# A change to a kernel

A Trainium2 kernel in raw Bass. Each change is traced through the code before it is run; then its result is given, and at the end why.

## The inputs

From the reference program:

~~~python
kernel_name = 'mk_gnn_preln_d2_gnn_r8_1e7563'
~~~

The reference program's inputs, by name, type and shape:

~~~text
x: float32 [12500, 64]
src: int32 [200000]
dst: int32 [200000]
edge_attr_50: float32 [200000, 50]
L0_gnn_W1: float32 [64, 64]
L0_gnn_b1: float32 [64]
L0_gnn_W2: float32 [64, 64]
L0_gnn_b2: float32 [64]
L0_gnn_W3: float32 [64, 64]
L0_gnn_b3: float32 [64]
L1_gnn_W_pre: float32 [64, 64]
L1_gnn_b_pre: float32 [64]
L1_gnn_W_rad: float32 [64, 50]
L1_gnn_b_rad: float32 [64]
L1_gnn_W_post: float32 [64, 64]
L1_gnn_b_post: float32 [64]
~~~

## The kernel

This version passes the check below. Parts that the changes do not touch are left out, as marked.

~~~python
from contextlib import ExitStack, nullcontext
import concourse.bass as bass
import numpy as np
from concourse import mybir
F32 = mybir.dt.float32
BF16 = mybir.dt.bfloat16
# ... lines 7 to 12 stand in the diff
REDUCE = bass.bass_isa.ReduceOp
P = 128
NODES, EDGES, D, RADIAL = 12500, 200000, 64, 50
WINDOWS = -(-NODES // P)
LAST = NODES - (WINDOWS - 1) * P
PAD_NODES = WINDOWS * P
SPAN = 160
MORE = 128
SUMS = PAD_NODES + SPAN
BLOCK_TILES = 8
BLOCK = BLOCK_TILES * P
BLOCKS = -(-EDGES // BLOCK)
TILES = BLOCKS * BLOCK_TILES
SLOTS = 4
ROUNDS = BLOCKS // SLOTS
ROUND_TILES = SLOTS * BLOCK_TILES
GATHERED = 16 * BLOCK_TILES
GROUP = 7
GROUPS = WINDOWS // GROUP
# ... lines 32 to 50 stand in the diff
    return 2 * p + 1
POST = 2 * GCN_LAYERS + 1
def gnn_program(nc, x, src, dst, radial, W1, b1, W2, b2, W3, b3, W_pre, b_pre, W_rad, b_rad, W_post, b_post, out):
    ctx = ExitStack()
    with ctx:
        def sbuf(name, shape, dt=F32):
            return ctx.enter_context(nc.sbuf_tensor(name, shape, dt))
        def sem(name):
            return ctx.enter_context(nc.semaphore(name))
        def cut(buffer, at, n):
            return buffer[:, at:at + n]
# ... lines 62 to 64 left out
        row_i = sbuf("row_i", [P, TILES], I32)
        dst_rel = sbuf("dst_rel", [P, TILES])
# ... lines 67 to 79 stand in the diff
        ring = sbuf("ring", [P, 4 * TILES])
        src_i = cut(ring, 0, TILES).bitcast(I32)
        dst_i = cut(ring, TILES, TILES).bitcast(I32)
        dst_rem = cut(ring, 2 * TILES, TILES // 2).bitcast(BF16)
        dst_win = cut(ring, 3 * TILES, TILES // 2).bitcast(BF16)
        count_bytes = ring[:, :].rearrange("p (h n) -> p h n", h=2)
        count_ring = ring[:, :].bitcast(F8).rearrange("p (h q n) -> p h q n", h=2, n=P)
# ... lines 87 to 98 left out
        iota_block = cut(more_flat, 0, P).bitcast(BF16).rearrange("p (n k) -> p n k", n=P)
# ... lines 100 to 129 stand in the diff
        iota = sbuf("iota", [P, SPAN])
        iota16 = sbuf("iota16", [P, SPAN], BF16)
# ... lines 132 to 149 stand in the diff
        check = sbuf("check", [P, 2])
        mode_f = sbuf("mode_f", [1, 8])
        mode = sbuf("mode", [1, 8], I32)
        deg = sbuf("deg", [P, WINDOWS])
        root = sbuf("root", [P, WINDOWS])
        dinv = sbuf("dinv", [P, WINDOWS])
        mean = sbuf("mean", [P, WINDOWS])
# ... lines 157 to 166 left out
        ps = ctx.enter_context(nc.psum_tensor("ps", [P, 8, 512], F32))
        ps_sum = ps[:, 0:2, :]
        ps_filt = ps[:, 2:4, :]
        ps_dense = ps[:, 2:4, 0:3 * D]
        ps_z = ps[:, 4:6, :]
# ... lines 172 to 179 stand in the diff
        xs_loaded = sem("xs_loaded")
        radial_ones = sem("radial_ones")
        radial_loaded = [sem(f"radial_loaded{j}") for j in range(SLOTS)]
        gathered = [sem(f"gathered{j}") for j in range(SLOTS)]
        gather_turn = sem("gather_turn")
        sp_turn = sem("sp_turn")
        pe_turn = sem("pe_turn")
        act_turn = sem("act_turn")
        dve_turn = sem("dve_turn")
        consts_made = sem("consts_made")
        row_ready = sem("row_ready")
        block_range = sem("block_range")
        range_all = sem("range_all")
        step = sem("step")
        deg_hot = sem("deg_hot")
        deg_used = sem("deg_used")
# ... lines 196 to 206 stand in the diff
        check_ready = sem("check_ready")
# ... lines 208 to 225 left out
        dense_ready = sem("dense_ready")
        dense_summed = sem("dense_summed")
        dense_taken = sem("dense_taken")
# ... lines 229 to 289 left out
        def earlier(pair):
            return nc.s_assert_within(pair - 1, 0, PAIRS - 2, skip_runtime_bounds_check_because="pair is over 0")
# ... lines 292 to 316 left out
        def _(sp):
# ... lines 318 to 377 left out
            first = (GROUPS - 1) * GROUP
            sp.dma_start(out[first * P:(WINDOWS - 1) * P, :].rearrange("(w p) f -> p w f", p=P),
                         node[:, first:WINDOWS - 1, :]).then_inc(out_written, 16)
            sp.dma_start(out[(WINDOWS - 1) * P:NODES, :], node[0:LAST, WINDOWS - 1, :]).then_inc(out_written, 16)
            sp.wait_ge(out_written, 16 * (GROUPS + 1))
        @block.gpsimd
        def _(pool):
            nc.gpsimd.memset(xs[:, WINDOWS - 1, :], 0.0).then_inc(xs_cleared, 1)
# ... lines 386 to 411 stand in the diff
                    c = j * BLOCK_TILES + k
# ... lines 413 to 416 left out
            pool.wait_ge(table_written, 16 * GROUPS)
# ... lines 418 to 442 left out
        def _(act):
# ... lines 444 to 458 left out
            for h in range(2):
                act.sem_inc(counts_written[h], 16)
# ... lines 461 to 464 left out
            def stage_rows(at, i, j):
                nc.scalar.copy(row_stage[:, j * BLOCK_TILES:(j + 1) * BLOCK_TILES],
# ... lines 467 to 476 stand in the diff
            at = Pass(act, FUSED)
# ... lines 478 to 483 stand in the diff
                    act.wait_ge(found_kept, i * 2 + (h + 1))
                    act.wait_ge(dense_ready, i * 2 + (h + 1))
# ... lines 486 to 524 left out
        def _(dve):
            steps = [0]
            def then(ins):
                ins.then_inc(step, 1)
                steps[0] += 1
            def settle():
                dve.wait_ge(step, steps[0])
            def layernorm(n):
# ... lines 533 to 551 left out
                nc.vector.tensor_tensor(node[:, :, :], node[:, :, :], over_features(rstd[:, :]),
                                        ALU.mult).then_inc(h_ready, GROUPS)
            def one_hot(to, columns, tile0, rel):
                for k in range(BLOCK_TILES):
# ... lines 556 to 563 stand in the diff
                                               ALU.is_equal)
            def split_rows(at, i, j):
                whole = rows[:, j, :].rearrange("p (k f) -> p k f", f=D)
                high, middle = split_upper[j % 2][:, :, 0:D], split_upper[j % 2][:, :, D:]
                def after(k):
                    dve.wait_ge(split_step, at.turn(i, j) * 3 + k)
# ... lines 570 to 578 left out
            def add_sum(at, i, j, n):
                dve.wait_ge(summed, at.turn(i, j + 3))
                first = dve.value_load(base[0:1, bass.ds(at.block(i, j), 1)], min_val=0, max_val=NODES)
                to = sumT[0:n, bass.ds(first, SPAN)]
                dve.wait_ge(slot_free, at.turn(i, j + SLOTS))
                nc.vector.tensor_tensor(to, to, ps_sum[0:n, j % 2, 0:SPAN], ALU.add).then_inc(slot_free, 1)
# ... lines 585 to 603 left out
            def take_dense(p, i, h):
                dve.wait_ge(dense_ready, i * 2 + (p * HEAD + h + 3))
                nc.vector.tensor_reduce(dense_sum[:, h, :], ps_dense[:, h, :].rearrange("p (c f) -> p f c", c=3),
                                        AX.X, ALU.add).then_inc(dense_summed, 1)
                dve.wait_ge(dense_summed, i * 2 + (p * HEAD + h + 3))
                mine = node[:, bass.ds(i * 2 + h, 1), :].rearrange("p a f -> p (a f)")
                nc.vector.scalar_tensor_tensor(mine, dense_sum[:, h, :], 1.0 / UNIT, mine,
                                               ALU.mult, ALU.add).then_inc(dense_taken, 1)
# ... lines 612 to 665 left out
            def unclamp(done, at):
# ... lines 667 to 680 left out
                then_alone(nc.vector.tensor_single_scalar(more[:, :], span_i[:, :], MORE.bit_length() - 1,
                                                          ALU.logical_shift_right))
# ... lines 683 to 689 stand in the diff
            dve.wait_ge(loaded, 16 * N_LOADS)
            dve.wait_ge(consts_made, N_CONSTS)
# ... lines 692 to 696 left out
            then(nc.vector.tensor_single_scalar(row_i[:, :], dst_i, P - 1, ALU.bitwise_and))
# ... lines 698 to 717 stand in the diff
            then(nc.vector.tensor_reduce(pick[:, :], ident[:, :].rearrange("p (s n) -> p s n", n=SUB), AX.X, ALU.add))
            with dve.Fori(0, BLOCKS // 2) as b2:
                for a in range(2):
                    dve.wait_ge(deg_used, b2 * 2 + (a + 1))
# ... lines 722 to 731 stand in the diff
            then(nc.vector.tensor_copy(base[:, :], clamped[0:1, :]))
# ... lines 733 to 746 stand in the diff
            settle()
# ... lines 748 to 758 left out
            nc.vector.tensor_copy(mode[:, 0:2], mode_f[:, 0:2]).then_inc(tail_known, 1)
# ... lines 760 to 793 stand in the diff
            dve.wait_ge(check_ready, 1)
# ... lines 795 to 824 stand in the diff
            def project(p):
                settle()
                at = steps[0]
                def parts_of(g2, h, mine):
                    part = [parts[:, groups(g2 * 2 + h), c * D:(c + 1) * D] for c in range(3)]
                    def after(k):
                        dve.wait_ge(step, g2 * 8 + (at + h * 4 + k))
# ... lines 832 to 840 left out
                with dve.Fori(0, GROUPS // 2) as g2:
                    for h in range(2):
                        mine = node[:, groups(g2 * 2 + h), :]
                        z = z_of(PROJECT(p), g2, h)
                        if p < GCN_LAYERS:
                            nc.vector.tensor_tensor(mine, z, over_features(dinv[:, groups(g2 * 2 + h)]),
                                                    ALU.mult).then_inc(z_used, 1)
                            parts_of(g2, h, mine)
                        else:
                            nc.vector.tensor_tensor(mine, z, over_windows(bias[:, B_PRE, :], GROUP),
                                                    ALU.add).then_inc(z_used, 1)
                if p < GCN_LAYERS:
# ... lines 853 to 877 stand in the diff
                nc.vector.tensor_tensor(found[:, :], found[:, :], found_ring[:, h, :], ALU.add).then_inc(found_kept, 1)
# ... lines 879 to 905 stand in the diff
                with dve.If(at.rounds > PAIRS):
# ... lines 907 to 913 left out
            count = dve.alloc_register("dve_count")
            dve.reg_mov(count, 1)
            dve.sem_inc(split_ready, 1)
            dve.sem_inc(found_kept, 2)
# ... lines 918 to 939 stand in the diff
            then(nc.vector.tensor_scalar(mode_f[:, 4:5], all_found, float(PAIRS), None, ALU.mult))
# ... lines 941 to 1007 left out
        def _(pe):
# ... lines 1009 to 1027 left out
            def product(to, j, mats, messages):
                for k in range(BLOCK_TILES):
                    of = msg[:, j % 2, k * D:(k + 1) * D] if messages else rows[:, j, k * D:(k + 1) * D]
                    s = nc.tensor.matmul(to, of, mats[:, k, :], start=(k == 0), stop=(k == BLOCK_TILES - 1))
                return s
            def product_split(to, j):
                for k in range(BLOCK_TILES):
                    mat = onehot16[:, j % 2, k, :]
                    nc.tensor.matmul(to, split_upper[j % 2][:, k, :], mat, start=(k == 0), stop=False,
                                     skip_group_check=True)
                    s = nc.tensor.matmul(to[0:D, :], split_low[j % 2][:, k, :], mat, start=False,
                                         stop=(k == BLOCK_TILES - 1), skip_group_check=True)
# ... lines 1040 to 1046 stand in the diff
                                         start=(q == 0), stop=(q == WINDOWS - 1))
                d.then_inc(dense_ready, 1)
# ... lines 1049 to 1067 left out
            def edge_pass(p):
# ... lines 1069 to 1096 left out
                                dense_turn(pe, pair_next, at.pairs, dense, j % 2, j % 2 == 1)
# ... lines 1098 to 1107 stand in the diff
            def deg_block(b, a, first, last):
# ... lines 1109 to 1118 left out
            deg_block(BLOCKS - 2, 0, False, False)
# ... lines 1120 to 1197 stand in the diff
                            whole_block(at, i, j, ps_more_fused[j % 2])
            count = pe.alloc_register("pe_count")
# ... lines 1200 to 1202 left out
            pe.wait_ge(z_used, (PROJECT(0) + 1) * GROUPS + 2)
# ... lines 1204 to 1210 stand in the diff
                if p:
# ... lines 1212 to 1252 left out
~~~

## The check

Each version is built for the chip and then run in the instruction-level simulator with its race detector on. The run must end, and the outputs must be finite and agree with the reference within bounds. A version can fail by a data race, a semaphore race, a deadlock, NaN or inf, wrong values, a read of memory that it has not written, or a refusal by the build. The simulator fills memory that was never written with NaN and refuses most reads of bytes that still belong to an earlier tile.

## Change 1, to the kernel above

~~~diff
--- before.py
+++ after.py
@@ -7,6 +7,7 @@
 F16 = mybir.dt.float16
 F8 = mybir.dt.float8e4
 I32 = mybir.dt.int32
+I16 = mybir.dt.int16
 ALU = mybir.AluOpType
 ACT = mybir.ActivationFunctionType
 AX = mybir.AxisListType
@@ -32,19 +33,27 @@
 HEAD = 50
 HEAD_NODES = HEAD * P
 PAIRS = HEAD // 2
-SUB = 8
-SETS = 4
-STRIDE = 1024
-TURNS = P // SUB
+SUB = 4
+PER_EVICT = 2
+TURNS = P // (SUB * PER_EVICT)
+TURNS_A_CHUNK = TURNS // 2
+CHUNK = TURNS_A_CHUNK * PER_EVICT
 SUBS = HEAD * P // SUB
+CHUNKS = SUBS // CHUNK
 JOINT = SUB * WINDOWS
-MAIN = 2
-EXTRA = 1
+KEYS = 5
+KEY_COLUMNS = KEYS * P
+TILE_ROW = JOINT + KEY_COLUMNS + P
+TILE_RING = 8
+RING_WORDS = TILE_RING * TILE_ROW // 2
+QUIET_TURNS = 2
+DENSE_STEP = WINDOWS // (TURNS - QUIET_TURNS)
 UNIT = 16
 GCN_LAYERS = 3
 PASSES = GCN_LAYERS + 1
 EPS = 1e-5
-assert BLOCKS % SLOTS == 0 and SUB * WINDOWS <= STRIDE and (P // SUB) % SETS == 0 and WINDOWS % GROUP == 0 and GROUPS % 2 == 0 and HEAD % 2 == 0 and P // SUB // SETS == 4
+assert BLOCKS % SLOTS == 0 and JOINT <= 512 and WINDOWS % GROUP == 0 and GROUPS % 2 == 0 and HEAD % 2 == 0
+assert DENSE_STEP * (TURNS - QUIET_TURNS) == WINDOWS and RING_WORDS + TILES <= HEAD_NODES and TILE_RING & (TILE_RING - 1) == 0
 def PROJECT(p):
     return 2 * p
 def COLLECT(p):
@@ -67,13 +76,10 @@
         row_stage = sbuf("row_stage", [P, ROUND_TILES], I32)
         node = sbuf("node", [P, WINDOWS, D])
         sumT = sbuf("sumT", [P, SUMS])
-        joint_flat = sumT[:, 0:HEAD_NODES].bitcast(F16)
-        joint_main = [[joint_flat[:, k * JOINT:(k + 1) * JOINT] for k in range(a * MAIN, (a + 1) * MAIN)]
-                      for a in range(SETS)]
-        joint_extra = [[joint_flat[:, k * JOINT:(k + 1) * JOINT]
-                        for k in range(SETS * MAIN + a * EXTRA, SETS * MAIN + (a + 1) * EXTRA)] for a in range(2)]
-        joint_of = sumT[:, (SETS * MAIN + 2 * EXTRA) * JOINT // 2:(SETS * MAIN + 2 * EXTRA) * JOINT // 2 + TILES]
-        src_rem = sbuf("src_rem", [P, TILES], F16)
+        tile_words = sumT[:, 0:RING_WORDS]
+        tile_ring = tile_words.bitcast(F16)
+        joint_of = sumT[:, RING_WORDS:RING_WORDS + TILES]
+        key_of = sbuf("key_of", [P, TILES])
         wide = sbuf("wide", [P, WINDOWS * 3 * D // 2])
         xs = cut(wide, 0, WINDOWS * D).rearrange("p (w f) -> p w f", f=D)
         parts = wide[:, :].bitcast(BF16).rearrange("p (w n) -> p w n", n=3 * D)
@@ -100,30 +106,30 @@
         rel_more = sbuf("rel_more", [P, BLOCK_TILES])
         rows_flat = sbuf("rows_flat", [P, SLOTS * BLOCK_TILES * D])
         rows = rows_flat[:, :].rearrange("p (j n) -> p j n", j=SLOTS)
-        sub_start = sbuf("sub_start", [P, SUBS])
         msg_flat = sbuf("msg_flat", [P, 2 * BLOCK_TILES * D])
         msg = msg_flat[:, :].rearrange("p (a n) -> p a n", a=2)
         split = [words.bitcast(BF16) for words in (cut(hot, BLOCK_TILES * (SPAN + D), BLOCK_TILES * 3 * D // 2),
                                                    cut(msg_flat, 0, BLOCK_TILES * 3 * D // 2))]
         split_upper = [s[:, 0:BLOCK_TILES * 2 * D].rearrange("p (k n) -> p k n", n=2 * D) for s in split]
         split_low = [s[:, BLOCK_TILES * 2 * D:].rearrange("p (k n) -> p k n", n=D) for s in split]
-        range_p = cut(msg_flat, 0, 2 * BLOCKS)
-        range_p1 = cut(msg_flat, 2 * BLOCKS, 2 * BLOCKS)
+        clamped = cut(msg_flat, 0, BLOCKS)
+        lowest = cut(msg_flat, BLOCKS, BLOCKS)
+        highest = cut(msg_flat, 2 * BLOCKS, BLOCKS)
+        unordered = cut(msg_flat, 3 * BLOCKS, 1)
         stage_fn = sbuf("stage_fn", [P, 2, GROUP * P])
         stage_flat = stage_fn[:, :, :].rearrange("p h n -> p (h n)")
-        src_main = [cut(stage_flat, a * MAIN * P // 2, MAIN * P // 2).bitcast(F16).rearrange("p (n k) -> p n k", n=P)
-                    for a in range(SETS)]
-        src_extra = [cut(stage_flat, (SETS * MAIN + a * EXTRA) * P // 2, EXTRA * P // 2).bitcast(F16).rearrange(
-            "p (n k) -> p n k", n=P) for a in range(2)]
-        hots_end = (SETS * MAIN + 2 * EXTRA) * P // 2
-        iota_main = cut(stage_flat, hots_end, P * MAIN // 2).bitcast(F16).rearrange("p (n k) -> p n k", n=P)
-        iota_joint = cut(stage_flat, hots_end + P * MAIN // 2, JOINT // 2).bitcast(F16)
+        iota_tile = cut(stage_flat, 0, KEY_COLUMNS // 2).bitcast(F16)
         dst_lo = sumT[:, 0:TILES].bitcast(I32)
         dst_hi = sumT[:, TILES:2 * TILES].bitcast(I32)
-        sub_count = sumT[0:1, 0:SUBS]
-        sub_end = sumT[0:1, SUBS:2 * SUBS]
-        sub_tmp = sumT[0:1, 2 * SUBS:3 * SUBS]
-        sub_i = sumT[0:1, 3 * SUBS:4 * SUBS].bitcast(I32)
+        tile_most = sumT[:, HEAD_NODES:HEAD_NODES + TILES]
+        tile_least = sumT[:, HEAD_NODES + TILES:HEAD_NODES + 2 * TILES]
+        tile_minus = sumT[:, HEAD_NODES + 2 * TILES:HEAD_NODES + 3 * TILES]
+        tile_base = dst_lo
+        sub_count = sumT[0:1, HEAD_NODES:HEAD_NODES + SUBS]
+        sub_end = sumT[0:1, HEAD_NODES + SUBS:HEAD_NODES + 2 * SUBS]
+        sub_tmp = sumT[0:1, HEAD_NODES + 2 * SUBS:HEAD_NODES + 3 * SUBS]
+        sub_first = sumT[0:1, 0:SUBS].bitcast(I32)
+        sub_last = sumT[0:1, SUBS:2 * SUBS].bitcast(I32)
         tmp = sbuf("tmp", [P, GROUP, D])
         base_f = tmp[:, :, :].rearrange("p w f -> p (w f)")[0:1, 0:BLOCKS]
         iota_i = tmp[:, :, :].rearrange("p w f -> p (w f)").bitcast(I32)
@@ -132,18 +138,18 @@
         ident = sbuf("ident", [P, P])
         both_halves = sbuf("both_halves", [P, D])
         pick = sbuf("pick", [P, P // SUB])
+        ordered = sbuf("ordered", [P, 1])
         start = sbuf("start", [P, WINDOWS])
         one = sbuf("one", [P, 1])
         span_f = sbuf("span_f", [1, BLOCKS])
-        block_no = sumT[0:1, 4 * SUBS:4 * SUBS + BLOCKS]
-        block_min = sumT[0:1, 4 * SUBS + BLOCKS:4 * SUBS + 2 * BLOCKS]
+        block_no = sumT[0:1, 2 * TILES:2 * TILES + BLOCKS]
+        block_min = sumT[0:1, 2 * TILES + BLOCKS:2 * TILES + 2 * BLOCKS]
         base_shift = sbuf("base_shift", [P, BLOCKS])
         span_i = sbuf("span_i", [1, BLOCKS], I32)
         base = sbuf("base", [1, BLOCKS], I32)
         more = sbuf("more", [1, BLOCKS], I32)
-        sub_table = sbuf("sub_table", [1, 2 * (SUBS + SETS)], I32)
-        by_sets = sub_table[:, 0:2 * SUBS].rearrange("a (s two k) -> a s two k", two=2, k=SETS)
-        sub_tile, sub_more = by_sets[:, :, 0, :], by_sets[:, :, 1, :]
+        sub_steps = sbuf("sub_steps", [1, SUBS + CHUNK], I16)
+        chunk_steps = sbuf("chunk_steps", [1, CHUNKS + SLOTS], I32)
         found = sbuf("found", [P, TURNS])
         found_ring = sbuf("found_ring", [P, 2, TURNS])
         check_p = sbuf("check_p", [P, 2])
@@ -172,8 +178,9 @@
         ps_more = ps[:, 4, 0:MORE]
         ps_t = [ps[:, a:a + 2, :].rearrange("p a n -> p (a n)") for a in (6, 2)]
         ps_deg = ps[:, 0, 0:WINDOWS]
-        ps_sub = ps[0:1, 4:6, 0:P // SUB // 2 * HEAD]
-        ps_count = [ps[:, 4 + 2 * a:6 + 2 * a, 0:JOINT // 2] for a in range(2)]
+        ps_sub = ps[0:1, 4:8, 0:P // SUB // 4 * HEAD]
+        ps_count = [ps[:, 4 + 2 * a:6 + 2 * a, 0:JOINT] for a in range(2)]
+        ps_mark = ps[:, 2, 508:512]
         ps_more_fused = [ps[:, a, 2 * MORE:3 * MORE] for a in range(2)]
         loaded = sem("loaded")
         xs_cleared = sem("xs_cleared")
@@ -196,11 +203,10 @@
         deg_ready = sem("deg_ready")
         sub_counted = sem("sub_counted")
         sub_ready = sem("sub_ready")
-        main_ready = sem("main_ready")
-        main_used = sem("main_used")
-        extra_ready = [sem(f"extra_ready{a}") for a in range(2)]
-        extra_used = [sem(f"extra_used{a}") for a in range(2)]
-        turns_made = sem("turns_made")
+        tile_ready = sem("tile_ready")
+        tile_done = sem("tile_done")
+        counted = sem("counted")
+        ring_cleared = sem("ring_cleared")
         sub_copied = sem("sub_copied")
         counts_written = [sem(f"counts_written{h}") for h in range(2)]
         found_kept = sem("found_kept")
@@ -386,26 +392,27 @@
             nc.gpsimd.memset(ident[:, :], 0.0).then_inc(consts_made, 1)
             nc.gpsimd.memset(one[:, :], 1.0).then_inc(consts_made, 1)
             nc.gpsimd.memset(found[:, :], 0.0).then_inc(consts_made, 1)
-            nc.gpsimd.memset(sub_table[:, 2 * SUBS:], 0).then_inc(consts_made, 1)
+            nc.gpsimd.memset(sub_steps[:, SUBS:], 0).then_inc(consts_made, 1)
+            nc.gpsimd.memset(chunk_steps[:, CHUNKS:], 0).then_inc(consts_made, 1)
             nc.gpsimd.iota(iota_i[:, 0:SPAN], pattern=[[1, SPAN]], base=0, channel_multiplier=0).then_inc(consts_made, 1)
             nc.gpsimd.iota(iota_i[:, SPAN:SPAN + WINDOWS], pattern=[[MORE, WINDOWS]], base=SPAN,
                            channel_multiplier=0).then_inc(consts_made, 1)
             nc.gpsimd.iota(iota_block, pattern=[[1, P], [0, 2]], base=0, channel_multiplier=0,
-                           allow_small_or_imprecise_dtypes=True).then_inc(consts_made, 1)
-            nc.gpsimd.iota(sub_start[:, :], pattern=[[STRIDE, SUBS]], base=0, channel_multiplier=0,
                            allow_small_or_imprecise_dtypes=True).then_inc(consts_made, 1)
             nc.gpsimd.iota(block_no, pattern=[[1, BLOCKS]], base=0, channel_multiplier=0,
                            allow_small_or_imprecise_dtypes=True).then_inc(consts_made, 1)
             pool.wait_ge(consts_made, N_CONSTS - 1)
             nc.gpsimd.affine_select(out=ident[:, :], in_=ident[:, :], compare_op=ALU.not_equal, fill=1.0,
                                     base=0, pattern=[[-1, P]], channel_multiplier=1).then_inc(consts_made, 1)
-            pool.wait_ge(block_range, 2)
-            nc.gpsimd.partition_all_reduce(range_p1, range_p, P, REDUCE.max).then_inc(range_all, 1)
+            pool.wait_ge(block_range, 1)
+            nc.gpsimd.partition_all_reduce(tile_most, dst_rel[:, :], P, REDUCE.max).then_inc(range_all, 1)
+            nc.gpsimd.partition_all_reduce(tile_least, tile_minus, P, REDUCE.max).then_inc(range_all, 1)
             pool.wait_ge(z_used, (PROJECT(0) + 1) * GROUPS + 2)
-            nc.gpsimd.iota(iota_joint, pattern=[[1, JOINT]], base=0, channel_multiplier=0,
-                           allow_small_or_imprecise_dtypes=True).then_inc(turns_made, 1)
-            nc.gpsimd.iota(iota_main, pattern=[[1, P], [0, MAIN]], base=0, channel_multiplier=0,
-                           allow_small_or_imprecise_dtypes=True).then_inc(turns_made, 1)
+            nc.gpsimd.iota(iota_tile, pattern=[[1, KEY_COLUMNS]], base=0, channel_multiplier=0,
+                           allow_small_or_imprecise_dtypes=True).then_inc(ring_cleared, 1)
+            pool.wait_ge(sub_ready, 1)
+            nc.gpsimd.memset(tile_words, 0.0).then_inc(ring_cleared, 1)
+            nc.gpsimd.memset(count_bytes[:, 1, :], 0.0).then_inc(ring_cleared, 1)
             def gather(at, i, j):
                 pool.sem_inc(gather_turn, 1)
                 for k in range(BLOCK_TILES):
@@ -467,10 +474,11 @@
                                row_i[:, bass.ds(at.round(i) * ROUND_TILES + j * BLOCK_TILES, BLOCK_TILES)]
                                ).then_inc(rows_staged, 1)
             def evict(i, h, t):
-                act.wait_ge(main_used, i * (2 * TURNS) + (h * TURNS + t + 1 + SETS))
+                act.wait_ge(counted, i * (2 * TURNS) + (h * TURNS + t + 1))
                 act.sem_inc(act_turn, 1)
                 of = ps_count[t % 2].rearrange("p a (q d) -> p a q d", d=SUB)
-                to = count_ring[:, h, :, t * SUB:(t + 1) * SUB].rearrange("p (a q) d -> p a q d", a=2)
+                to = count_ring[:, h, :, t * (SUB * PER_EVICT):(t + 1) * (SUB * PER_EVICT)].rearrange(
+                    "p q (a d) -> p a q d", a=PER_EVICT)
                 nc.scalar.activation(to, of, ACT.Identity, scale=float(UNIT), saturate=True,
                                      accum_out=found_ring[:, h, t:t + 1]).then_inc(sub_copied, 1)
             act.wait_ge(tail_known, 1)
@@ -478,6 +486,7 @@
             for j in range(SLOTS):
                 stage_rows(at, 0, j)
             act.wait_ge(consts_made, N_CONSTS)
+            act.wait_ge(ring_cleared, 3)
             with act.Fori(0, PAIRS) as i:
                 for h in range(2):
                     act.wait_ge(counts_written[h], i * 16 + 16)
@@ -556,8 +565,6 @@
                     one = nc.vector.tensor_scalar(to[:, k, :], columns, rel[:, bass.ds(tile0 + k, 1)], None,
                                                   ALU.is_equal)
                 return one
-            def tile_hots(to, columns, of):
-                return nc.vector.tensor_tensor(to, columns, of.unsqueeze(1).to_broadcast(to.shape), ALU.is_equal)
             def pair_hots(to, columns, of):
                 return nc.vector.tensor_tensor(to, columns.unsqueeze(1).to_broadcast(to.shape),
                                                of.rearrange("p (m k) -> p m k", k=2).unsqueeze(2).to_broadcast(to.shape),
@@ -683,7 +690,7 @@
                 then_alone(nc.vector.memset(base_shift[:, :], 0.0))
                 dve.drain()
             dve.sem_inc(slot_free, SLOTS)
-            dve.sem_inc(dense_taken, 2)
+            dve.sem_inc(dense_taken, 3)
             dve.sem_inc(dense_summed, 2)
             dve.sem_inc(z_used, 2)
             dve.sem_inc(out_ready, 1)
@@ -698,20 +705,18 @@
             then(nc.vector.tensor_single_scalar(dst_lo, dst_i, SUB - 1, ALU.bitwise_and))
             then(nc.vector.tensor_single_scalar(dst_hi, dst_i, SUB.bit_length() - 1, ALU.logical_shift_right))
             settle()
+            nc.vector.tensor_scalar(tile_minus, dst_rel[:, :], -1.0, None, ALU.mult).then_inc(block_range, 1)
             then(nc.vector.tensor_copy(dst_rem, row_i[:, :]))
-            then(nc.vector.scalar_tensor_tensor(joint_of, dst_hi, float(STRIDE), dst_lo, ALU.mult, ALU.add))
             then(nc.vector.tensor_single_scalar(dst_i, dst_i, 7, ALU.logical_shift_right))
             settle()
             then(nc.vector.tensor_copy(dst_win, dst_i))
             by_block = dst_rel[:, :].rearrange("p (b k) -> p b k", k=BLOCK_TILES)
-            nc.vector.tensor_reduce(range_p[:, 0:BLOCKS], by_block, AX.X, ALU.min, negate=True).then_inc(block_range, 1)
-            nc.vector.tensor_reduce(range_p[:, BLOCKS:], by_block, AX.X, ALU.max).then_inc(block_range, 1)
             settle()
             then(nc.vector.tensor_single_scalar(row_i[:, :], src_i, P - 1, ALU.bitwise_and))
             then(nc.vector.tensor_single_scalar(dst_i, src_i, 7, ALU.logical_shift_right))
             settle()
-            then(nc.vector.tensor_copy(src_rem[:, :], row_i[:, :]))
-            then(nc.vector.scalar_tensor_tensor(joint_of, dst_i, float(SUB), joint_of, ALU.mult, ALU.add))
+            then(nc.vector.scalar_tensor_tensor(key_of[:, :], dst_hi, float(P), row_i[:, :], ALU.mult, ALU.add))
+            then(nc.vector.scalar_tensor_tensor(joint_of, dst_i, float(SUB), dst_lo, ALU.mult, ALU.add))
             settle()
             nc.vector.scalar_tensor_tensor(row_i[:, :], row_i[:, :], float(WINDOWS), dst_i,
                                            ALU.mult, ALU.add).then_inc(row_ready, 1)
@@ -722,10 +727,21 @@
                     tiles = bass.ds(b2 * (2 * BLOCK_TILES) + a * BLOCK_TILES, BLOCK_TILES)
                     pair_hots(rem_hot[:, a, :, :, :], iota_block, dst_rem[:, tiles])
                     pair_hots(win_hot[:, a, :, :, :], iota_block[:, 0:WINDOWS, :], dst_win[:, tiles]).then_inc(deg_hot, 1)
-            dve.wait_ge(range_all, 1)
-            then(nc.vector.tensor_scalar(range_p1[:, 0:BLOCKS], range_p1[:, 0:BLOCKS], -1.0, None, ALU.mult))
-            settle()
-            lowest, clamped = range_p1[:, 0:BLOCKS], range_p[:, 0:BLOCKS]
+            dve.wait_ge(range_all, 2)
+            then(nc.vector.tensor_reduce(highest, tile_most.rearrange("p (b k) -> p b k", k=BLOCK_TILES), AX.X, ALU.max))
+            then(nc.vector.tensor_reduce(lowest, tile_least.rearrange("p (b k) -> p b k", k=BLOCK_TILES), AX.X, ALU.max,
+                                         negate=True))
+            then(nc.vector.tensor_tensor(tile_minus[:, 0:TILES - 1], tile_most[:, 0:TILES - 1], tile_least[:, 1:TILES],
+                                         ALU.add))
+            then(nc.vector.tensor_copy(tile_base, tile_most))
+            settle()
+            then(nc.vector.tensor_reduce(unordered, tile_minus[:, 0:TILES - 1], AX.X, ALU.max))
+            then(nc.vector.tensor_single_scalar(tile_base, tile_base, SUB.bit_length() - 1, ALU.logical_shift_right))
+            settle()
+            then(nc.vector.tensor_scalar(ordered[:, :], unordered, 0.0, None, ALU.is_le))
+            then(nc.vector.scalar_tensor_tensor(key_of[:, 1:TILES], tile_base[:, 0:TILES - 1], -float(P),
+                                                key_of[:, 1:TILES], ALU.mult, ALU.add))
+            settle()
             then(nc.vector.tensor_scalar(clamped, lowest, float(HEAD_NODES), None, ALU.max))
             settle()
             then(nc.vector.tensor_tensor(base_shift[:, :], clamped, lowest, ALU.subtract))
@@ -733,14 +749,14 @@
             then(nc.vector.tensor_tensor(by_block, by_block,
                                          clamped.unsqueeze(2).to_broadcast((P, BLOCKS, BLOCK_TILES)),
                                          ALU.subtract))
-            then(nc.vector.tensor_tensor(span_f[:, :], range_p1[0:1, BLOCKS:], clamped[0:1, :], ALU.subtract))
+            then(nc.vector.tensor_tensor(span_f[:, :], highest[0:1, :], clamped[0:1, :], ALU.subtract))
             settle()
             then(nc.vector.tensor_scalar(block_min, span_f[:, :], float(MORE - SPAN), 0.0, ALU.add, ALU.max))
             settle()
             then(nc.vector.tensor_copy(span_i[:, :], block_min))
             settle()
             then(nc.vector.tensor_single_scalar(more[:, :], span_i[:, :], MORE.bit_length() - 1, ALU.logical_shift_right))
-            then(nc.vector.tensor_scalar(block_min, range_p1[0:1, BLOCKS:], float(HEAD_NODES), float(4 * BLOCKS),
+            then(nc.vector.tensor_scalar(block_min, highest[0:1, :], float(HEAD_NODES), float(4 * BLOCKS),
                                          ALU.is_lt, ALU.mult))
             settle()
             then(nc.vector.tensor_tensor(block_min, block_min, block_no, ALU.add))
@@ -760,34 +776,26 @@
             dve.wait_ge(deg_used, BLOCKS + 2)
             nc.vector.tensor_copy(deg[:, :], ps_deg).then_inc(deg_ready, 1)
             dve.wait_ge(sub_counted, 1)
-            then(nc.vector.tensor_copy(sub_count.rearrange("a (w b s) -> a b s w", b=2, s=P // SUB // 2),
+            then(nc.vector.tensor_copy(sub_count.rearrange("a (w b s) -> a b s w", b=4, s=P // SUB // 4),
                                        ps_sub.rearrange("a b (s w) -> a b s w", w=HEAD)))
             settle()
             then(nc.vector.memset(sub_tmp, 0.0))
             settle()
             then(nc.vector.tensor_tensor_scan(sub_end, sub_count, sub_tmp, 0.0, ALU.add, ALU.add))
             settle()
-            def sets_of(subs):
-                return subs.rearrange("a (s k) -> a s k", k=SETS)
-            def shifted(to, of):
-                then(nc.vector.tensor_copy(sub_i, of))
-                settle()
-                then(nc.vector.tensor_single_scalar(to, sets_of(sub_i), 7, ALU.logical_shift_right))
-                settle()
             then(nc.vector.tensor_tensor(sub_tmp, sub_end, sub_count, ALU.subtract))
-            settle()
-            shifted(sub_tile, sub_tmp)
-            then(nc.vector.tensor_scalar(sub_tmp, sub_end, -1.0, 0.0, ALU.add, ALU.max))
-            settle()
-            shifted(sub_more, sub_tmp)
-            then(nc.vector.tensor_tensor(sets_of(sub_tmp), sub_more, sub_tile, ALU.subtract))
-            settle()
-            then(nc.vector.tensor_scalar(sub_tmp, sub_tmp, float(1 - MAIN + EXTRA - 1), 0.0, ALU.add, ALU.max))
-            settle()
-            then(nc.vector.tensor_copy(sub_i, sub_tmp))
-            settle()
-            nc.vector.tensor_single_scalar(sub_more, sets_of(sub_i), EXTRA.bit_length() - 1,
-                                           ALU.logical_shift_right).then_inc(sub_ready, 1)
+            then(nc.vector.tensor_copy(sub_last, sub_end))
+            settle()
+            then(nc.vector.tensor_copy(sub_first, sub_tmp))
+            then(nc.vector.tensor_single_scalar(sub_last, sub_last, 7, ALU.logical_shift_right))
+            settle()
+            then(nc.vector.tensor_single_scalar(sub_first, sub_first, 7, ALU.logical_shift_right))
+            settle()
+            by_chunk = [subs.rearrange("a (c s) -> a c s", s=CHUNK) for subs in (sub_first, sub_last)]
+            then(nc.vector.tensor_tensor(chunk_steps[:, 0:CHUNKS], by_chunk[1][:, :, CHUNK - 1], by_chunk[0][:, :, 0],
+                                         ALU.subtract))
+            nc.vector.tensor_tensor(sub_steps[:, 0:SUBS], sub_last, sub_first, ALU.subtract).then_inc(sub_ready, 1)
+            settle()
             dve.wait_ge(sub_ready, 1)
             then(nc.vector.memset(sumT[:, HEAD_NODES:], 0.0))
             nc.vector.tensor_reduce(check_p[:, 1:2], deg[:, 0:HEAD], AX.X, ALU.add).then_inc(check_ready, 1)
@@ -795,30 +803,23 @@
             nc.vector.tensor_scalar(deg[:, :], deg[:, :], 1.0, None, ALU.add).then_inc(root_wanted, 1)
             dve.wait_ge(root_ready, 1)
             then(nc.vector.reciprocal(dinv[:, :], root[:, :]))
-            extra_turn = [dve.alloc_register(f"dve_extra{a}") for a in range(2)]
-            for turn in extra_turn:
-                dve.reg_mov(turn, 1)
-            def joint_hot(to, sub, t):
-                return nc.vector.tensor_scalar(to, iota_joint, sub_start[:, bass.ds(sub, 1)], joint_of[:, bass.ds(t, 1)],
-                                               ALU.add, ALU.is_equal)
-            def extra_hots(a, sub, t):
-                turn = dve.snap(extra_turn[a], min_val=1, max_val=1 << 16)
-                dve.wait_ge(extra_used[a], turn)
-                tile_hots(src_extra[a], iota_main[:, :, 0:EXTRA], src_rem[:, bass.ds(t, EXTRA)])
-                for k in range(EXTRA):
-                    made = joint_hot(joint_extra[a][k], sub, t + k)
-                made.then_inc(extra_ready[a], 1)
-                dve.reg_add(extra_turn[a], extra_turn[a], 1)
-            def extra_tile(t0, step):
-                return nc.s_assert_within(
-                    t0 + step * EXTRA + MAIN, 0, TILES - EXTRA,
-                    skip_runtime_bounds_check_because="an edge of the head lies in the tile, and the last "
-                                                      "EXTRA tiles hold none")
-            def counted(value, top):
-                return nc.s_assert_within(dve.snap(value), 0, top,
-                                          skip_runtime_bounds_check_because="it was made from a count of edges")
-            tile_regs = [dve.alloc_register(f"dve_tile{a}") for a in range(SETS)]
-            more_regs = [dve.alloc_register(f"dve_more{a}") for a in range(SETS)]
+            tile = dve.alloc_register("dve_tile")
+            dve.reg_mov(tile, 0)
+            steps_regs = [dve.alloc_register(f"dve_steps{j}") for j in range(SLOTS)]
+            def make_tile():
+                t = dve.snap(tile, min_val=0, max_val=TILES - 1)
+                row = (t & (TILE_RING - 1)) * TILE_ROW
+                dve.wait_ge(tile_done, t + 1)
+                nc.vector.tensor_scalar(tile_ring[:, bass.ds(row, JOINT)], iota_tile[:, 0:JOINT], joint_of[:, bass.ds(t, 1)],
+                                        None, ALU.is_equal)
+                nc.vector.tensor_scalar(tile_ring[:, bass.ds(row + JOINT, KEY_COLUMNS)], iota_tile, key_of[:, bass.ds(t, 1)],
+                                        None, ALU.is_equal).then_inc(tile_ready, 1)
+                dve.reg_add(tile, tile, 1)
+            def chunk_tiles(j):
+                n = dve.snap(steps_regs[j], min_val=0, max_val=TILES - 1)
+                with dve.If(n > 0):
+                    with dve.Fori(0, n):
+                        make_tile()
             def z_of(s, g2, h):
                 dve.wait_ge(z_ready, g2 * 2 + (s * GROUPS + h + 1))
                 return ps_z[:, h, 0:GROUP * D].rearrange("p (w f) -> p w f", f=D)
@@ -853,25 +854,6 @@
                     steps[0] += 4 * GROUPS
                     settle()
                     dve.drain().then_inc(parts_ready, 1)
-            def subs(s4):
-                for a in range(SETS):
-                    sub = s4 * SETS + a
-                    t0 = counted(tile_regs[a], EDGES // P)
-                    n = counted(more_regs[a], TILES // EXTRA)
-                    if a == SETS - 1:
-                        dve.load(tile_regs + more_regs, sub_table[0:1, bass.ds((s4 + 1) * (2 * SETS), 2 * SETS)])
-                    dve.wait_ge(main_used, s4 * SETS + (a + 1))
-                    tile_hots(src_main[a], iota_main, src_rem[:, bass.ds(t0, MAIN)])
-                    for k in range(MAIN):
-                        made = joint_hot(joint_main[a][k], sub, t0 + k)
-                    made.then_inc(main_ready, 1)
-                    with dve.If(n > 0):
-                        with dve.If(n > 1):
-                            with dve.Fori(0, n >> 1) as m2:
-                                for b in range(2):
-                                    extra_hots(b, sub, extra_tile(t0, m2 * 2 + b))
-                        with dve.If((n & 1) > 0):
-                            extra_hots(0, sub, extra_tile(t0, n - 1))
             def keep_found(i, h):
                 dve.wait_ge(sub_copied, i * (2 * TURNS) + ((h + 1) * TURNS + 2))
                 dve.wait_ge(found_kept, i * 2 + (h + 2))
@@ -879,27 +861,30 @@
             def build_and_first_layer():
                 dve.wait_ge(table_written, 16 * GROUPS)
                 at = Pass(dve, FUSED)
+                make_tile()
                 with dve.Fori(0, PAIRS) as i:
+                    dve.load(steps_regs, chunk_steps[0:1, bass.ds(i * SLOTS, SLOTS)])
                     for j in range(SLOTS):
-                        h = j // 2
-                        for q in range(2):
-                            subs(i * (2 * P // SUB // SETS) + (j * 2 + q))
-                        if j == 0:
-                            with dve.If(i > 0):
-                                last = earlier(i)
-                                take_dense(0, last, 0)
-                                keep_found(last, 1)
-                                with dve.If(last < at.rounds):
-                                    add_sum(at, last, SLOTS - 1, D)
-                        if j == 2:
-                            with dve.If(i > 0):
-                                take_dense(0, earlier(i), 1)
-                            keep_found(i, 0)
+                        chunk_tiles(j)
                         with dve.If(i < at.rounds):
                             whole_block(at, i, j)
                             if j:
                                 add_sum(at, i, j - 1, D)
                             add_more(at, i, j, ps_more_fused[j % 2])
+                        if j == 0:
+                            with dve.If(i > 0):
+                                last = earlier(i)
+                                keep_found(last, 1)
+                                with dve.If(last < at.rounds):
+                                    add_sum(at, last, SLOTS - 1, D)
+                        if j == 1:
+                            with dve.If(i > 0):
+                                take_dense(0, earlier(i), 0)
+                        if j == 2:
+                            keep_found(i, 0)
+                        if j == 3:
+                            with dve.If(i > 0):
+                                take_dense(0, earlier(i), 1)
                 keep_found(PAIRS - 1, 1)
                 with dve.If(at.rounds > PAIRS - 1):
                     add_sum(at, PAIRS - 1, SLOTS - 1, D)
@@ -918,22 +903,23 @@
             layernorm(2)
             project(0)
             dve.wait_ge(sub_ready, 1)
-            dve.wait_ge(turns_made, 2)
-            dve.load(tile_regs + more_regs, sub_table[0:1, 0:2 * SETS])
+            dve.wait_ge(ring_cleared, 3)
             build_and_first_layer()
-            dve.wait_ge(sub_copied, SUBS + 2)
+            dve.wait_ge(sub_copied, HEAD * TURNS + 2)
             dve.wait_ge(found_kept, HEAD + 2)
             nc.vector.tensor_reduce(check_p[:, 0:1], found[:, :], AX.X, ALU.add).then_inc(check_ready, 1)
-            dve.wait_ge(main_used, SUBS + SETS)
+            dve.wait_ge(counted, HEAD * TURNS)
             then(nc.vector.memset(sumT[:, 0:HEAD_NODES], 0.0))
             take_dense(0, PAIRS - 1, 0)
             take_dense(0, PAIRS - 1, 1)
             settle()
-            dve.wait_ge(dense_taken, HEAD + 2)
+            dve.wait_ge(dense_taken, HEAD + 3)
             dve.wait_ge(check_all, 1)
             then(nc.vector.tensor_scalar(mean[:, 1:2], check[:, 1:2], float(UNIT), None, ALU.mult))
             settle()
             then(nc.vector.tensor_tensor(mean[:, 2:3], check[:, 0:1], mean[:, 1:2], ALU.is_equal))
+            settle()
+            then(nc.vector.tensor_tensor(mean[:, 2:3], mean[:, 2:3], ordered[:, :], ALU.mult))
             settle()
             all_found = mean[0:1, 2:3]
             then(nc.vector.tensor_tensor(mode_f[:, 2:3], mode_f[:, 0:1], all_found, ALU.mult))
@@ -1040,7 +1026,7 @@
                 return s
             def dense_window(p, i, h):
                 pe.wait_ge(counts_loaded[h], i * 16 + (16 * (p - 1) * PAIRS + 16))
-                pe.wait_ge(dense_taken, i * 2 + (p * HEAD + h + 1))
+                pe.wait_ge(dense_taken, i * 2 + (p * HEAD + h + 2))
                 pe.sem_inc(pe_turn, 1)
                 for q in range(WINDOWS):
                     d = nc.tensor.matmul(ps_dense[:, h, :], count_ring[:, h, q, :], parts[:, q, :],
@@ -1098,10 +1084,8 @@
                 if with_dense:
                     dense_rest(pe, at.pairs, pair_next, dense)
             pe.sem_inc(deg_used, 2)
-            pe.sem_inc(dense_ready, 2)
-            pe.sem_inc(main_used, SETS)
-            for a in range(2):
-                pe.sem_inc(extra_used[a], 1)
+            pe.sem_inc(dense_ready, 1)
+            pe.sem_inc(tile_done, TILE_RING)
             pe.sem_inc(summed, 2)
             pe.wait_ge(loaded, 16 * N_LOADS)
             pe.wait_ge(consts_made, N_CONSTS)
@@ -1120,78 +1104,71 @@
             deg_block(BLOCKS - 1, 1, False, True)
             pe.wait_ge(deg_ready, 1)
             for s in range(P // SUB):
-                at = s % (P // SUB // 2) * HEAD
-                n = nc.tensor.matmul(ps_sub[:, s // (P // SUB // 2), at:at + HEAD], pick[:, s:s + 1], deg[:, 0:HEAD],
+                at = s % (P // SUB // 4) * HEAD
+                n = nc.tensor.matmul(ps_sub[:, s // (P // SUB // 4), at:at + HEAD], pick[:, s:s + 1], deg[:, 0:HEAD],
                                      start=True, stop=True)
             n.then_inc(sub_counted, 1)
-            extra_turn = [pe.alloc_register(f"pe_extra{a}") for a in range(2)]
-            for turn in extra_turn:
-                pe.reg_mov(turn, 1)
-            def joint_tile(to, sources, joint, k, first):
-                for c in range(2):
-                    m = nc.tensor.matmul(to[:, c, :], sources[:, :, k], joint[k][:, c * (JOINT // 2):(c + 1) * (JOINT // 2)],
-                                         start=first, stop=True, skip_group_check=not first)
-                return m
-            cuts = [0, WINDOWS // 2, WINDOWS]
-            def dense_part(i, h, part):
-                if part == 0:
-                    pe.wait_ge(sub_copied, i * (2 * TURNS) + ((h + 1) * TURNS + 2))
-                    pe.wait_ge(dense_taken, i * 2 + (h + 1))
-                    pe.sem_inc(pe_turn, 1)
-                for q in range(cuts[part], cuts[part + 1]):
+            tile, row, key = (pe.alloc_register(name) for name in ("pe_tile", "pe_row", "pe_key"))
+            pe.reg_mov(tile, 0)
+            pe.reg_mov(row, 0)
+            pe.reg_mov(key, JOINT - P)
+            steps_regs = [pe.alloc_register(f"pe_steps{a}") for a in range(CHUNK)]
+            def tile_product(to, at, key_at, first):
+                return nc.tensor.matmul(to, tile_ring[:, bass.ds(at + key_at, P)], tile_ring[:, bass.ds(at, JOINT)],
+                                        start=first, stop=True, skip_group_check=not first)
+            def sub_product(to, steps):
+                pe.reg_alu(key, key, P, ALU.add)
+                pe.reg_alu(key, key, JOINT + KEY_COLUMNS, ALU.min)
+                tile_product(to, pe.snap(row, min_val=0, max_val=(TILE_RING - 1) * TILE_ROW),
+                             pe.snap(key, min_val=JOINT, max_val=JOINT + KEY_COLUMNS), True)
+                n = pe.snap(steps, min_val=0, max_val=TILES - 1)
+                with pe.If(n > 0):
+                    with pe.Fori(0, n):
+                        pe.reg_add(tile, tile, 1)
+                        t = pe.snap(tile, min_val=1, max_val=TILES - 1)
+                        at = pe.snap((t & (TILE_RING - 1)) * TILE_ROW)
+                        pe.wait_ge(tile_ready, t + 1)
+                        tile_product(to, at, JOINT, False).then_inc(tile_done, 1)
+                        pe.reg_mov(row, at)
+                        pe.reg_mov(key, JOINT)
+            def dense_step(i, h, part):
+                for q in range(part * DENSE_STEP, (part + 1) * DENSE_STEP):
                     d = nc.tensor.matmul(ps_dense[:, h, :], count_ring[:, h, q, :], parts[:, q, :],
                                          start=(q == 0), stop=(q == WINDOWS - 1))
-                if part == 1:
-                    d.then_inc(dense_ready, 1)
-            def extra_tiles(to, a):
-                pe.wait_ge(extra_ready[a], pe.snap(extra_turn[a]))
-                for k in range(EXTRA):
-                    m = joint_tile(to, src_extra[a], joint_extra[a], k, False)
-                m.then_inc(extra_used[a], 1)
-                pe.reg_add(extra_turn[a], extra_turn[a], 1)
-            more_regs = [pe.alloc_register(f"pe_more{a}") for a in range(SETS)]
-            def subs(s4):
-                for a in range(SETS):
-                    n = nc.s_assert_within(pe.snap(more_regs[a]), 0, TILES // EXTRA,
-                                           skip_runtime_bounds_check_because="it was made from a count of edges")
-                    if a == SETS - 1:
-                        pe.load(more_regs, sub_table[0:1, bass.ds((s4 + 1) * (2 * SETS) + SETS, SETS)])
-                    to = ps_count[a % 2]
-                    def main_begins():
-                        pe.wait_ge(sub_copied, s4 * SETS + (a + 1))
-                        pe.wait_ge(main_ready, s4 * SETS + (a + 1))
-                        pe.sem_inc(pe_turn, 1)
-                        for k in range(MAIN - 1):
-                            joint_tile(to, src_main[a], joint_main[a], k, k == 0)
-                    def main_ends():
-                        joint_tile(to, src_main[a], joint_main[a], MAIN - 1, False).then_inc(main_used, 1)
-                    with pe.If(n > 0):
-                        main_begins()
-                        with pe.If(n > 1):
-                            with pe.Fori(0, n >> 1):
-                                for b in range(2):
-                                    extra_tiles(to, b)
-                        with pe.If((n & 1) > 0):
-                            extra_tiles(to, 0)
-                        main_ends()
-                    with pe.Else():
-                        main_begins()
-                        main_ends()
+                    if q == part * DENSE_STEP:
+                        d.then_inc(counted, 1)
+                    if q == WINDOWS - 1:
+                        d.then_inc(dense_ready, 1)
+            def mark():
+                nc.tensor.matmul(ps_mark, iota16[:, 0:P], iota16[:, 0:4], start=True, stop=True).then_inc(counted, 1)
             def build_and_first_layer():
                 at = Pass(pe, FUSED)
+                pe.wait_ge(tile_ready, 1)
                 with pe.Fori(0, PAIRS) as i:
                     for j in range(SLOTS):
-                        with pe.Fori(0, 2) as q:
-                            subs(i * (2 * P // SUB // SETS) + j * 2 + q)
-                        if j < 2:
-                            with pe.If(i > 0):
-                                dense_part(earlier(i), 1, j)
-                        else:
-                            dense_part(i, 0, j - 2)
+                        h = j // 2
+                        pe.load(steps_regs, sub_steps[0:1, bass.ds((i * SLOTS + j) * CHUNK, CHUNK)])
+                        for u in range(TURNS_A_CHUNK):
+                            turn = j % 2 * TURNS_A_CHUNK + u
+                            pe.wait_ge(sub_copied, i * (2 * TURNS) + (h * TURNS + turn + 1))
+                            for a in range(PER_EVICT):
+                                sub_product(ps_count[turn % 2][:, a, :], steps_regs[u * PER_EVICT + a])
+                            if turn < QUIET_TURNS:
+                                mark()
+                                continue
+                            if turn == QUIET_TURNS:
+                                pe.wait_ge(sub_copied, i * (2 * TURNS) + (h * TURNS + 2))
+                                pe.wait_ge(dense_taken, i * 2 + (h + 1))
+                                pe.sem_inc(pe_turn, 1)
+                            dense_step(i, 1 - h, turn - QUIET_TURNS)
                         with pe.If(i < at.rounds):
                             whole_block(at, i, j, ps_more_fused[j % 2])
-                for part in range(2):
-                    dense_part(PAIRS - 1, 1, part)
+                pe.wait_ge(sub_copied, HEAD * TURNS + 2)
+                pe.wait_ge(dense_taken, HEAD + 1)
+                for q in range(WINDOWS):
+                    d = nc.tensor.matmul(ps_dense[:, 1, :], count_ring[:, 1, q, :], parts[:, q, :],
+                                         start=(q == 0), stop=(q == WINDOWS - 1))
+                d.then_inc(dense_ready, 1)
                 with pe.If(at.rounds > PAIRS):
                     with pe.Fori(PAIRS, at.rounds) as i:
                         for j in range(SLOTS):
@@ -1204,7 +1181,7 @@
             pe.wait_ge(parts_ready, 1)
             pe.wait_ge(sub_ready, 1)
             pe.wait_ge(tail_known, 1)
-            pe.load(more_regs, sub_table[0:1, SETS:2 * SETS])
+            pe.wait_ge(ring_cleared, 3)
             build_and_first_layer()
             pe.wait_ge(mode_ready, 1)
             for p in range(PASSES):
~~~

### Trace

1. Hunks in order.
- `I16` is added.
- Constants: SUB=4, PER_EVICT=2, TURNS=16, CHUNK=16, SUBS=1600, CHUNKS=100, JOINT=392, KEY_COLUMNS=640, TILE_ROW=1160, RING_WORDS=4640, DENSE_STEP=98//14=7.
- Buffers: `tile_ring`, `joint_of`, `key_of`, `iota_tile`, `tile_most/least/minus`, the `sub_*` aliases, `sub_steps` (int16), `chunk_steps`.
- PSUM: `ps_sub` in banks 4-7, `ps_count` in 4-5 and 6-7, `ps_mark` in bank 2 columns 508:512.
- Semaphores: `tile_ready`, `tile_done`, `counted`, `ring_cleared` replace main, extra and `turns_made`.
- Pool: all-reduces, iota and clears. ACT: `evict`. DVE: ranges, keys, steps, `make_tile`, reordered takes. PE: `sub_product`, `dense_step`, `mark`. The seeds of `dense_taken` (3) and `dense_ready` (1) change.

2. Sizes. TILES=1568, and 4640+1568=6208 fits 6400. `tile_minus` ends at 6400+4704=11104 and `sub_tmp` at 11200, below SUMS=12704. `sub_last` covers words 1600..3200 and `joint_of` starts at 4640, so the step tables spare it. `block_no` at 3136 overlaps `sub_last`, but its last use precedes the wait on `sub_counted`. SBUF loses `src_rem`, `sub_start` and `sub_table` (12768 bytes) and gains about 10 KB, so it shrinks.

3. N_CONSTS: one memset becomes two and the `sub_start` iota goes. The count is unchanged.

4. Ranges. Pool waits `block_range` 1, raised by the `tile_minus` write; `dst_rel` was settled earlier. DVE waits `range_all` 2 before overwriting `tile_minus` and `dst_rel`. `tile_base` aliases `dst_lo`, whose last reader, the `joint_of` op, is followed by `settle()`. The sign holds: `tile_least` is minus the minimum, and max minus next minimum must be at most 0.

5. Are the keys right? Tile t holds (dst>>2 minus the previous tile's max>>2)*128 + src remainder. PE starts with key JOINT-P, so sub 0 reads JOINT. When sub s crosses into tile t, the previous tile's largest sub is s, so key JOINT is right. If s ends exactly at a tile edge, `128>>7` = 1 steps on, key 0 matches nothing and s+1 reads offset 1. Past five keys, `ALU.min` gives JOINT+640, the 128 cleared columns. The highest read is 7*1160+1032+128=9280, exactly the ring. A tile spanning more lowers the found count, and `all_found` becomes 0. Values to 639 are exact in fp16.

6. Ring reuse. `tile_done` is seeded 8. Tile 8 waits 9, which comes from the first product on tile 1. Matmuls complete in program order, so tile 0's reads are over. PE waits t+1 on `tile_ready`; `make_tile` raises it on the second write. Per-chunk steps telescope to the sum of per-sub steps, since each sub starts where the last ends.

7. Initial contents. Pool clears `tile_words` and `count_bytes[:, 1, :]` after `sub_ready`; PE, DVE and ACT wait `ring_cleared` 3. The clears hit `dst_rem`/`dst_win`, last read while the degree hots were made. The dummy dense at i=0, h=0 reads zeros and finite `parts`, and nobody takes it.

8. Dense counts. `dense_ready`: seed 1, dummy 2, pair 0 half 0 gives 3, matching `take_dense`'s p*HEAD+h+3. ACT at i=0, h=1 needs 2, the dummy, which read half 1. Middle trip i=1, h=1: PE needs `dense_taken` 4, which is 3 plus take(0,0), done by DVE in j=1 while PE is in j=2. Last: PE needs 51=3+48 after pair 23; DVE ends at 53=HEAD+3. The next pass starts at 52, bank 2 taken. All agree.

9. `counted`: 32 per pair, 800 at the end, equal to HEAD*TURNS. ACT's turn t waits t+1. For turns 0 and 1 `mark()` raises it, for others the first matmul of the dense step, always behind the products. PE's turn t waits for t+1 against seed 2, so the eviction two turns back is over.

10. Can the loop lock? DVE `keep_found(last, 1)` at j=0 waits for all evictions of the last pair; their `counted` is raised before PE's block 3. ACT for i, h=1 needs `found_kept` 2i+2, raised by that same call. PE at chunk 2 needs take(i-1, 0), issued before chunk 2's tiles. Nothing closes a cycle.

11. `mark` writes bank 2, which holds `ps_dense[:, 0, :]`. Does it cut an open group? Dense groups run turns 2 to 15, so none is open. Does it meet DVE's read in `take_dense(0, earlier(i), 0)`? In chunk 0, DVE's last tile of chunk 1 (about 16 tiles ahead) already needed PE eight tiles further, past turn 1. In chunk 2, PE's `dense_taken` wait comes only at turn 2, after both marks. Order there comes from `tile_ready` when one of the first two subs steps to a new tile; DVE builds that after the take. Those subs hold about 128 edges, so a step is usual but not sure. Bytes are disjoint (508:512 against 0:192), but the Trainium skill's PSUM page says same-bank, same-quadrant accesses collide when simultaneous. Where `i < at.rounds`, DVE's take follows its block-1 hots by a few short ops, while PE must still run block 1's matmuls and two products. Actual overlap looks unlikely; it remains a real hole.

12. `evict` shapes: `of` is [P,2,98,4], `to` the same through "(a d)". `joint_of` is window*4+low bits, matching (q d). `ps_sub`: 8*50=400 columns in each of four banks, and the copy uses b=4, s=8, matching `s // 8`. Each product writes 392 fp32 in one bank, and the two PER_EVICT groups sit in different banks, so `start=True` clears only its own.

13. `pe.load` from an int16 table: whether registers take two-byte elements is not stated by the Trainium skill. Starts are multiples of 32 bytes. The int32-to-int16 write is an SBUF write and legal; steps are small.

14. Final clears: DVE waits `counted` 800 before zeroing `sumT[:, 0:HEAD_NODES]`, so all ring reads are over. `ordered` is settled long before its multiply.

15. Weighing: counts, layout and reuse all close. The riskiest new access is the ring row overwrite, closed by `dve.wait_ge(tile_done, t + 1)`. The open doubts are the mark in bank 2 against the take, possible only on some schedules, and then the int16 register load. The forecast is a pass, with a bank race as the main alternative.

Verdict before the run: it passes the check (chance of passing: 68 in 100).

### Result

The version failed with a data race.

~~~text
PsumBankConflict: PSUM bank conflict (core 0): PE WRITE(ps) and the earlier DVE READ(ps) both use PSUM bank 2, partitions 0-31, and nothing orders them: the earlier instruction is DVE instruction #2545 and engine PE is only synchronized with DVE instructions through #2543.
Prior Instruction I-3059 : DVE TensorReduce wait:S[dense_ready]>=R[DVE_tmp_3056] out=[dt.float32@dense_sum_set:[[128, 128], [1, 64]]] in=[dt.float32@ps_set+1024:[[4096, 128], [1, 64], [64, 3]]] op=AluOpType.add axis=AxisListType.X  update:S[dense_summed]++1
Current Instruction I-10309 :  PE Matmult out=[dt.float32@ps_set+1532:[[4096, 128], [1, 4]]] in=[dt.bfloat16@iota16_set:[[160, 128], [1, 4]], dt.bfloat16@iota16_set:[[160, 128], [1, 128]]] start_tensor_calc=True stop_tensor_calc=True tile_size=(128, 128) tile_position=(0, 0)  update:S[counted]++1
~~~

## Trying a fix

Step 11 found this fault. PE's write at `ps_set+1532` is `ps_mark` (bank 2, column 508); DVE's read at `+1024`, instruction #2545, is `take_dense` of half 0, and PE is ordered only through #2543. The mark needs a bank that its own turn already orders.

~~~diff
--- before.py
+++ after.py
@@ -181,5 +181,5 @@
         ps_sub = ps[0:1, 4:8, 0:P // SUB // 4 * HEAD]
         ps_count = [ps[:, 4 + 2 * a:6 + 2 * a, 0:JOINT] for a in range(2)]
-        ps_mark = ps[:, 2, 508:512]
+        ps_mark = [ps[:, 4 + 2 * a, 508:512] for a in range(2)]
         ps_more_fused = [ps[:, a, 2 * MORE:3 * MORE] for a in range(2)]
         loaded = sem("loaded")
@@ -1140,6 +1140,6 @@
                     if q == WINDOWS - 1:
                         d.then_inc(dense_ready, 1)
-            def mark():
-                nc.tensor.matmul(ps_mark, iota16[:, 0:P], iota16[:, 0:4], start=True, stop=True).then_inc(counted, 1)
+            def mark(a):
+                nc.tensor.matmul(ps_mark[a], iota16[:, 0:P], iota16[:, 0:4], start=True, stop=True).then_inc(counted, 1)
             def build_and_first_layer():
                 at = Pass(pe, FUSED)
@@ -1155,5 +1155,5 @@
                                 sub_product(ps_count[turn % 2][:, a, :], steps_regs[u * PER_EVICT + a])
                             if turn < QUIET_TURNS:
-                                mark()
+                                mark(turn % 2)
                                 continue
                             if turn == QUIET_TURNS:
~~~

Each mark now follows its turn's products in bank 4 or 6. The turn's `sub_copied` wait puts it after the old eviction, and `counted` puts it before the new one. Columns 508:512 lie past the 392 product columns. `start=True` clears written-bits only, after all sums of that turn, and the next product starts afresh. No count or space total changes. What remains is a fault elsewhere that the first one hid, so a pass is likely. Chance of passing: 85 in 100.

The patched version passed the check.

The run confirms that the bank-2 conflict is gone and that no second fault shows; the patched version was not run on a chip. The patch cures the fault: both marks leave the dense banks, for `j == 0` as for `j == 2`. It adds no wait and gives up no overlap or part of the change. Since each mark follows its turn's products, `counted` still tells ACT that they are complete.

## Why change 1 failed

The message's rule goes by bank and partitions, so disjoint bytes do not help. Before the change, `main_used` was raised by the products themselves, and `dense_part` waited for `dense_taken` before it wrote bank 2. The PSUM page of the Trainium skill makes simultaneous access to one bank and quadrant a `PSUM_COLLISION`, with wrong data for readers; on a turn 0 of chunk 2 with no step to a new tile nothing forbade the overlap, so a run on a chip could give wrong numbers or end with that error (not run).

The trace in hindsight. Step 11 found the exact pair and the hole, then discounted it with "Actual overlap looks unlikely". The check asks whether anything orders the accesses, so overlap in time was the wrong test, and step 15 carried that into a forecast of a pass.

The numbers of step 11 hold as averages, if the edges are spread evenly over the nodes. The head then holds about 200000 * 6400 / 12500 = 102400 edges; over 1600 subs that is about 64 each, so the first two subs hold about 128 together, and a chunk of 16 subs spans about 8 tiles. The argument that the last tile of chunk 1 puts PE past turn 1 of chunk 0 is sound on such counts, but it too rests on the data and is no bound. Two subs at turn 0 span roughly one tile on average, so over 24 pairs with a take, a turn with no step is quite possible. The printed `if turn < QUIET_TURNS:` with `mark()` and `continue`, ahead of the `dense_taken` wait, showed this before the run.

The int16 load doubted in step 13 also stands in the patched version, which passed the simulator.

To carry over. When a change adds a dummy matmul just to raise a semaphore, list every read and write of its PSUM bank by another engine on the same partitions, and for each find a wait that orders the two, whichever comes first. An order that exists only when a data-driven branch happens to be taken, or that rests on likely timing, does not count.
